# A change to a kernel

A Trainium2 kernel in raw Bass. Each change is traced through the code before it is run; then its result is given, and at the end why.

## The inputs

From the reference program:

~~~python
kernel_name = 'mk_cond_seq_d4_seqx_r8_1734e7'
~~~

The reference program's inputs, by name, type and shape:

~~~text
x: float32 [64, 32, 256]
itok_B_17_1546: int32 [64]
itok_B_1_2: int32 [64]
_lenS: int32 [64]
L0_cond_Wq: float32 [256, 256]
L0_cond_Wk: float32 [256, 256]
L0_cond_Wv: float32 [256, 256]
L0_cond_Wp: float32 [256, 256]
L0_cond_bp: float32 [256]
L0_cond_cW1: float32 [256, 1024]
L0_cond_cb1: float32 [1024]
L0_cond_cW2: float32 [1024, 256]
L0_cond_cb2: float32 [256]
L0_cond_mW1: float32 [512, 1024]
L0_cond_mb1: float32 [1024]
L0_cond_mW2: float32 [1024, 256]
L0_cond_mb2: float32 [256]
L1_cond_W_down: float32 [3, 256, 128]
L1_cond_b_down: float32 [3, 128]
L1_cond_W_up: float32 [3, 128, 256]
L1_cond_b_up: float32 [3, 256]
L1_cond_gamma: float32 [3, 256]
L1_cond_beta: float32 [3, 256]
L2_cond_W_down: float32 [3, 256, 128]
L2_cond_b_down: float32 [3, 128]
L2_cond_W_up: float32 [3, 128, 256]
L2_cond_b_up: float32 [3, 256]
L2_cond_ln_w: float32 [3, 256]
L2_cond_ln_b: float32 [3, 256]
L3_cond_W_down: float32 [3, 256, 128]
L3_cond_b_down: float32 [3, 128]
L3_cond_W_up: float32 [3, 128, 256]
L3_cond_b_up: float32 [3, 256]
L3_cond_ln_w: float32 [3, 256]
L3_cond_ln_b: float32 [3, 256]
~~~

## The kernel

This version passes the check below. Parts that the changes do not touch are left out, as marked.

~~~python
from contextlib import ExitStack
import concourse.bass as bass
from concourse import mybir
F32 = mybir.dt.float32
F32R = mybir.dt.float32r
I32 = mybir.dt.int32
ALU = mybir.AluOpType
ACT = mybir.ActivationFunctionType
AX = mybir.AxisListType
P = 128
B, T, V = 64, 32, 256
H = 4 * V
KD = 128
ROLES, LAYERS = 3, 3
VB = V // P
HB = H // P
Q = P // T
GT = 4
GR = GT * P
GB = GT * Q
NG = B // GB
# ... lines 22 to 24 left out
WIN = P // T
NW = B // WIN
MIXED = (4, 5)
MIXED_AT = MIXED[0] * WIN
MIXED_BATCHES = len(MIXED) * WIN
WAVES = {1: (0, 1, 2, 3), 2: (4, 5, 6, 7), 3: (8, 9, 10, 11), 4: (12, 13)}
LAST = (14, 15)
SLOTS = 4
SPOTS = 14
ROLE_COLS = NW - len(MIXED) + MIXED_BATCHES
# ... lines 35 to 40 left out
EARLY = 3
AW = 2 * V + 1
def build(nc, x, codes, roles, Wq, Wk, Wv, Wp, bp, cW1, cb1, cW2, cb2, mW1, mb1, mW2, mb2, adapters, out):
    x_rows = x.rearrange("b t v -> (b t) v")
    out_rows = out.rearrange("b t v -> (b t) v")
    with ExitStack() as ctx:
        def sb(name, shape, dt=F32, scope=ctx):
            return scope.enter_context(nc.sbuf_tensor(name, shape, dt))
        def sem(name):
            return ctx.enter_context(nc.semaphore(name))
        bank = [ctx.enter_context(nc.psum_tensor(f"bank{i}", [P, GR], F32)) for i in range(8)]
# ... lines 52 to 65 left out
        class Attention:
            def __init__(self, n, banks, scope):
                self.yz = sb(f"yz{n}", [P, VB, GR], scope=scope)
                self.xr = sb(f"xr{n}", [P, GT, V], scope=scope)
                self.pd = sb(f"pd{n}", [P, GT, P], scope=scope)
                self.row_max = sb(f"row_max{n}", [P, GT], scope=scope)
                self.shifted = sb(f"shifted{n}", [P, GT, T], scope=scope)
                self.expd = sb(f"expd{n}", [P, GT, T], scope=scope)
                self.row_sum = sb(f"row_sum{n}", [P, 2, GT], scope=scope)
                self.banks = [bank[b] for b in banks]
# ... lines 76 to 78 left out
        mixed_w = [sb(f"mixed_w{w}", [P, 2, AW]) for w in MIXED]
# ... lines 80 to 111 left out
        class Slot:
            def __init__(self, n):
                self.w = sb(f"adapter_w{n}", [P, 2, AW])
                self.rows = sb(f"adapter_rows{n}", [P, 2, V])
                self.up_bias = sb(f"up_bias{n}", [P, V])
# ... lines 117 to 123 left out
                self.rows_in = sem(f"adapter_rows_in{n}")
# ... lines 125 to 129 left out
                self.stored = sem(f"stored{n}")
        slots = [Slot(n) for n in range(SLOTS)]
# ... lines 132 to 144 left out
        class Last:
            def __init__(self, n, sum_bank, turn_bank):
                self.w = sb(f"last_w{n}", [P, LAYERS, AW])
                self.rows = sb(f"last_rows{n}", [P, LAYERS, 2, V])
                self.up_bias = sb(f"last_up_bias{n}", [P, V])
# ... lines 150 to 169 left out
                self.stored = sem(f"last_stored{n}")
        last = [Last(n, bank[n], bank[(4, 6)[n]]) for n in range(len(LAST))]
        first_y = [bank[0], bank[1]]
# ... lines 173 to 213 left out
        x_in = [sem(f"x_in{g}") for g in range(NG)]
        first_rows_in = [sem(f"first_rows_in{t}") for t in range(GT)]
        half_turned = sem("half_turned")
        half_xT_ready = sem("half_xT_ready")
        half_y_done = sem("half_y_done")
# ... lines 219 to 232 left out
        at_hi_ready = sem("at_hi_ready")
# ... lines 234 to 236 left out
        h_hi_ready = sem("h_hi_ready")
        h_lo_ready = sem("h_lo_ready")
        h_used = sem("h_used")
        cms_copied = sem("cms_copied")
        cms_hi_ready = sem("cms_hi_ready")
        cms_lo_ready = sem("cms_lo_ready")
# ... lines 243 to 250 stand in the diff
        def mm3(pe, o, w_hi_ap, w_lo_ap, r_hi_ap, r_lo_ap, first, last):
            pe.matmul(o, w_hi_ap, r_hi_ap, start=first, stop=False)
            pe.matmul(o, w_lo_ap, r_hi_ap, start=False, stop=False)
            return pe.matmul(o, w_hi_ap, r_lo_ap, start=False, stop=last)
        def linked(engine, counter, base):
# ... lines 256 to 261 left out
        def quarter(q):
            return slice(q * T, (q + 1) * T)
# ... lines 264 to 268 left out
        for n in range(HB - 2):
            core += [("D", n), ("H", n + 2)]
        core += [("D", HB - 2), ("Ha", HB), ("D", HB - 1), ("C", 0), ("Ha", HB + 1), ("Hb", HB), ("Hb", HB + 1)]
        for n in range(HB, 2 * HB - 2):
            core += [("D", n), ("H", n + 2)]
        core += [("D", 2 * HB - 2), ("D", 2 * HB - 1), ("F", 0)]
        ATTENTION = {0: {("H", 10): ("X", 2), ("H", 11): ("Y", 2), ("H", 13): ("S", 2), ("H", 14): ("P", 2),
                         ("H", 15): ("Z", 2)},
                     1: {("H", 2): ("A", 2), ("H", 3): ("B", 2), ("H", 4): ("X", 3), ("H", 5): ("Y", 3),
                         ("H", 6): ("S", 3), ("H", 7): ("P", 3), ("H", 11): ("Z", 3), ("H", 14): ("A", 3),
                         ("H", 15): ("B", 3)}}
        CHUNK_AT = {("H", n): n + 2 for n in range(2, 8)}
        SPOT = {step: n for n, step in enumerate(
            [("H", n) for n in range(2, HB)] + [("Ha", HB + 1)] + [("H", n) for n in range(HB + 2, 2 * HB)] +
            [("D", 2 * HB - 2)])}
        HALF = {step: n for n, step in enumerate(
            [("D", n) for n in range(1, HB - 1)] + [("Hb", HB + 1)] + [("D", n) for n in range(HB + 1, 2 * HB - 2)])}
        def turns(wave, spot):
            return [(w, spot - i) for i, w in enumerate(WAVES.get(wave, ()))]
        def ups(wave, spot):
            return [(w, at // 4) for w, at in turns(wave, spot) if at % 4 == 1 and 0 <= at // 4 < LAYERS]
        def downs(wave, spot):
            return [(w, at // 4) for w, at in turns(wave, spot) if at % 4 == 0 and 0 <= at // 4 < LAYERS]
        def norms(wave, spot):
            return [(w, at // 4) for w, at in turns(wave, spot) if at % 4 == 2 and 0 <= at // 4 < LAYERS]
        def starts(wave, spot):
# ... lines 295 to 304 stand in the diff
                for kind, w, layer in ([("U", *u) for u in ups(wave, spot)] + [("D", *d) for d in downs(wave, spot)] +
# ... lines 306 to 315 stand in the diff
        def slot_of(w):
            return slots[w % SLOTS]
        def w_loads(w, layer):
            return sum(1 for v in range(w % SLOTS, w + 1, SLOTS) if v not in MIXED for n in range(LAYERS)
                       if item(v, n) % 2 == item(w, layer) % 2 and (v < w or n <= layer))
        def row_loads(w, layer):
            return sum((WIN if v in MIXED else 1) * (2 if n == 0 else 1) for v in range(w % SLOTS, w + 1, SLOTS)
                       for n in range(LAYERS) if v < w or n <= layer)
        def batch_w(w, layer, q):
            return slot_of(w).w[:, q, :] if q < 2 else mixed_w[MIXED.index(w)][:, q - 2, :]
        def window_w(w, layer):
            return slot_of(w).w[:, item(w, layer) % 2, :]
        def w_is_in(engine, w, layer):
            if w in MIXED:
                engine.wait_ge(mixed_in[MIXED.index(w)], 16 * WIN * (layer + 1))
            else:
                engine.wait_ge(slot_of(w).w_in[item(w, layer) % 2], 16 * w_loads(w, layer))
        def x1_needed(w):
            return PRIMED + VB * next(n + 1 for n, (first, rows) in enumerate(GROUPS) if (w + 1) * P <= first + rows)
        def result_banks(g, n):
            first = 4 if GROUPS[g][0] >= AHEAD * GR and n < HB else 2
            return bank[first:first + VB]
        def columns(w):
            return slice(w * P, (w + 1) * P)
        def role_col(w):
            return w if w < MIXED[0] else w - len(MIXED) + MIXED_BATCHES
        def store_batches(engine, of_last, quarters):
            tail, n = last[of_last], ROLE_COLS + WIN * of_last
            places = [engine.value_load(role_table[0:1, n + q:n + q + 1], min_val=0, max_val=B - 1) for q in quarters]
            def go():
                engine.wait_ge(tail.x_ready, LAYERS + 1)
                for q, place in zip(quarters, places):
                    engine.dma_start(out[bass.ds(place, 1), :, :].rearrange("b t v -> (b t) v"), tail.x[quarter(q), :])\
                        .then_inc(tail.stored, 16)
# ... lines 350 to 352 left out
        def _(sp):
# ... lines 354 to 356 left out
            for at, n, b in ((CB1, 8, cb1), (MB1, 8, mb1), (BP, 2, bp), (CB2, 2, cb2), (MB2, 2, mb2)):
                sp.dma_start(bias_rows[at:at + n, :], b.rearrange("(j p) -> j p", p=P)).then_inc(bias_in, 16)
            n = 0
            for w, k in ((cW1, 1), (cW2, 4), (mW1, 1), (mW2, 4)):
                rows = w.rearrange("(c k p) m -> c p k m", k=k, p=P)
                for c in range(rows.shape[0]):
# ... lines 363 to 368 stand in the diff
                    sp.dma_start(stage[:, n % STAGES, :].rearrange("p (k m) -> p k m", k=k), rows[c])\
                        .then_inc(stage_in[n % STAGES], 16)
                    n += 1
            assert n == NCHUNK
            for layer, (wd, bd, wu, bu, gamma, beta) in enumerate(adapters):
                sp.dma_start(acol_rows[3 * layer:3 * layer + 3, :], bd).then_inc(adapter_in, 16)
# ... lines 375 to 419 left out
            def window_weights(w, layer):
                slot, k = slot_of(w), item(w, layer)
                if layer == 0:
                    roles_of[w] = ([role(MIXED[0] + WIN * MIXED.index(w) + q) for q in range(WIN)] if w in MIXED
                                   else [role(role_col(w))])
                if w in MIXED:
# ... lines 426 to 428 left out
                    else:
                        sp.wait_ge(filled[6], use["U", w, layer - 1] + 1)
                    for q in range(WIN):
                        load_w(batch_w(w, layer, q), roles_of[w][q], layer, mixed_in[MIXED.index(w)])
                else:
                    if k >= 2:
                        sp.wait_ge(slot.x_ready, k if w - SLOTS in MIXED and layer == 0 else k - 1)
                    load_w(slot.w[:, k % 2, :], roles_of[w][0], layer, slot.w_in[k % 2])
            def window_rows(w, layer):
                slot, k = slot_of(w), item(w, layer)
# ... lines 439 to 441 left out
                if w in MIXED:
                    for q in range(WIN):
                        load_rows(flat[quarter(q), :], roles_of[w][q], layer, T, slot.rows_in)
                        if layer == 0:
                            load_up_bias(slot.up_bias[quarter(q), :], roles_of[w][q], T, slot.rows_in)
                else:
                    load_rows(flat, roles_of[w][0], layer, P, slot.rows_in)
                    if layer == 0:
                        load_up_bias(slot.up_bias[:, :], roles_of[w][0], P, slot.rows_in)
            def last_weights():
                sp.wait_ge(h_used, PRIMED + 2 * HB * (NM - 1) + HB)
                for n, w in enumerate(LAST):
# ... lines 454 to 456 left out
                    load_up_bias(last[n].up_bias[:, :], roles_of[w][0], P, last[n].loaded)
# ... lines 458 to 475 left out
            for tail in last:
                sp.wait_ge(tail.stored, 16 * WIN)
        @block.gpsimd
        def _(pool):
# ... lines 480 to 500 left out
            def gather(g):
                for t in range(GT):
                    pool.indirect_dma_start(out=attention(g).xr[:, t, :], out_offset=None, in_=x_rows,
                                            in_offset=bass.IndirectOffsetOnAxis(ap=row_idx[:, g * GT + t:g * GT + t + 1],
                                                                                axis=0))\
                        .then_inc(x_in[g] if g else first_rows_in[t], 16)
            def store(x_tile, w, counter):
                pool.indirect_dma_start(out=out_rows, out_offset=bass.IndirectOffsetOnAxis(ap=row_idx[:, w:w + 1], axis=0),
                                        in_=x_tile[:, :], in_offset=None,
                                        bounds_check=B * T - 1, oob_is_err=False).then_inc(counter, 16)
# ... lines 511 to 513 left out
            pool.tensor_tensor(brow[:, 0, :], brow[:, 0, :], brow[:, 1, :], ALU.add).then_inc(brow_summed, 1)
# ... lines 515 to 517 left out
            def before(wave, spot):
                for w, layer in norms(wave, spot):
                    if layer == LAYERS - 1:
                        pool.wait_ge(slot_of(w).x_ready, item(w, layer) + 1)
                        store(slot_of(w).x, w, slot_of(w).stored)
            def after(wave, spot):
                for w, layer in ups(wave, spot):
                    slot, k = slot_of(w), item(w, layer)
# ... lines 526 to 541 left out
            for n, slot in enumerate(slots):
                pool.wait_ge(slot.stored, 16 * len(range(n, LAST[0], SLOTS)))
        @block.scalar
        def _(act):
# ... lines 546 to 548 left out
            def turned_weights(n):
                act.wait_ge(wT_turned, n + 1)
                act.activation(wT[:, n, :, :], two(bank[n][:, :]), ACT.Copy).then_inc(wT_copied, 1)
            def folded_weights(n):
                act.wait_ge(folded, n + 1)
                act.activation(fold[:, n, :, :], two(bank[3 - n][:, :]), ACT.Copy).then_inc(fold_ready, 1)
            def chunks(first, last_chunk):
                for c in range(first, last_chunk):
                    act.wait_ge(stage_in[c % STAGES], 16 * (c // STAGES + 1))
                    act.activation(high(slice(c * CHUNK, (c + 1) * CHUNK)), stage[:, c % STAGES, :], ACT.Copy)\
                        .then_inc(chunk_hi, 1)
            def first_half(stage_name, n):
                a, half_rows = attention(0), slice(n * GR // 2, (n + 1) * GR // 2)
                if stage_name == "X":
                    act.wait_ge(half_turned, n + 1)
                    act.activation(xT[:, :, half_rows], two(a.banks[n][:, :]), ACT.Copy).then_inc(half_xT_ready, 1)
                if stage_name == "Y":
                    act.wait_ge(half_y_done, n + 1)
                    act.activation(a.yz[:, :, half_rows], two(first_y[n][:, :]), ACT.Copy).then_inc(half_y_ready, 1)
            def attention_part(stage_name, g):
                a = attention(g)
                if stage_name == "X":
                    act.wait_ge(xT_turned, g)
                    for vb in range(VB):
                        act.activation(xT[:, vb, bass.ts(g, GR)], a.banks[vb][:, :], ACT.Copy).then_inc(xT_ready, 1)
                if stage_name == "Y":
                    act.wait_ge(y_done, g)
                    for vb in range(VB):
                        act.activation(a.yz[:, vb, :], a.banks[vb][:, :], ACT.Copy).then_inc(y_ready, 1)
                if stage_name == "S":
                    act.wait_ge(shifted_ready, g + 1)
                    act.activation(a.expd[:, :, :], a.shifted[:, :, :], ACT.Exp, scale=float(V) ** -0.5)\
                        .then_inc(exp_ready, 1)
                if stage_name == "Z":
                    act.wait_ge(z_done, g + 1)
                    for vb in range(VB):
                        act.activation(a.yz[:, vb, :], a.banks[vb][:, :], ACT.Copy).then_inc(z_ready, 1)
                if stage_name == "B":
                    for vb in range(VB):
                        act.wait_ge(at_done, VB * g + vb + 1)
                        act.activation(at_hi[:, g % 2, vb, :], a.banks[vb][:, :], ACT.Identity,
                                       bias=bias[:, BP + vb:BP + vb + 1]).then_inc(at_hi_ready, 1)
            def part(step, n, g):
                rows = slice(0, GROUPS[g][1])
                if step in ("H", "Hb"):
                    b = (CB1 if n < HB else MB1) + n % HB
                    act.wait_ge(hidden_done, 2 * HB * g + n + 1)
                    act.wait_ge(h_lo_ready, PRIMED + 2 * HB * g + max(n - 1, 0))
                    act.activation(h_full[:, n % 2, rows], bank[n % 2][:, rows], ACT.Gelu, bias=bias[:, b:b + 1])\
                        .then_inc(gelu_done, 1)
                    act.wait_ge(gelu_done, PRIMED + 2 * HB * g + n + 1)
                    act.wait_ge(h_used, PRIMED + 2 * HB * g + max(n - 1, 0))
                    act.activation(h_hi[:, n % 2, rows], h_full[:, n % 2, rows], ACT.Copy).then_inc(h_hi_ready, 1)
                if step == "C":
                    for vb in range(VB):
                        act.wait_ge(cms_copied, VB * g + vb + 1)
                        act.activation(cms_hi[:, vb, rows], cms[:, vb, rows], ACT.Copy).then_inc(cms_hi_ready, 1)
            def after(wave, spot):
                for w, layer in downs(wave, spot):
                    b = bank_of("D", w)
                    act.wait_ge(filled[b], use["D", w, layer] + 1)
# ... lines 610 to 616 stand in the diff
                    if n >= 2:
                        act.wait_ge(filled[6], use["U", *items[n - 2][1:]] + 1)
                    act.activation(window_h[:, n % 2, :], bank[b][:, 0:P], ACT.Gelu,
                                   bias=window_w(w, layer)[:, 2 * V:AW]).then_inc(emptied[b], 1)
# ... lines 621 to 627 stand in the diff
                        for q in range(WIN):
                            ins = act.activation(window_h[:, n % 2, quarter(q)], bank[b][:, quarter(q)], ACT.Gelu,
                                                 bias=batch_w(w, layer, q)[:, 2 * V:AW])
                        ins.then_inc(emptied[b], 1)
                for w, layer in turned(wave, spot):
                    n = order["T", w, layer]
                    act.wait_ge(filled[7], use["T", w, layer] + 1)
                    if n >= 2:
                        read_by = next(t[1:] for t, m in order.items() if t[0] == "T" and m == n - 2)
                        act.wait_ge(filled[bank_of("D", read_by[0])], use["D", *read_by] + 1)
                    act.activation(window_xT[:, n % 2, :, :], two(bank[7][:, 0:V]), ACT.Copy).then_inc(emptied[7], 1)
# ... lines 639 to 648 left out
            folded_weights(0)
            chunks(0, 1)
            folded_weights(1)
            act.wait_ge(bias_turned, 1)
            act.activation(bias[:, :], bank[3][:, 0:22], ACT.Copy).then_inc(bias_ready, 1)
            first_half("X", 0)
# ... lines 655 to 664 stand in the diff
            attention_part("S", 1)
            attention_part("B", 0)
            attention_part("Z", 1)
            for g in range(NM):
                for step in core:
                    part(*step, g)
                    if g == 0 and step == ("H", 1):
                        attention_part("B", 1)
# ... lines 673 to 676 left out
                    if g == 0 and step in CHUNK_AT:
                        chunks(CHUNK_AT[step], CHUNK_AT[step] + 1)
                    if g == 0 and step == ("H", 6):
                        act.wait_ge(acol_turned, 1)
                        act.activation(acol[:, :], bank[6][:, 0:21], ACT.Copy).then_inc(acol_ready, 1)
                    if step in ATTENTION.get(g, {}):
                        attention_part(*ATTENTION[g][step])
# ... lines 684 to 693 left out
        def _(dve):
# ... lines 695 to 710 left out
            link(dve.tensor_tensor(role_t, roles_i[:, :], neg, ALU.add))
# ... lines 712 to 716 left out
            dve.tensor_reduce(counts[:, :], same[:, :, :], AX.X, ALU.add)
# ... lines 718 to 724 left out
            link(dve.tensor_reduce(sums[:, :], parts[:, :, :], AX.X, ALU.add))
            dve.tensor_tensor(own_left, left_upto, left_before, ALU.subtract)
            link(dve.tensor_scalar(pure, all_before, nth, left_upto, ALU.add, ALU.subtract))
            dve.tensor_tensor(is_left, nth, own_left, ALU.is_lt)
            link(dve.tensor_scalar(place, pure, float(MIXED_AT), left_all, ALU.is_ge, ALU.mult))
            link(dve.tensor_tensor(pure, pure, place, ALU.add))
            link(dve.tensor_scalar(place, left_before, nth, float(MIXED_AT), ALU.add, ALU.add))
            link(dve.tensor_tensor(place, place, pure, ALU.subtract))
            link(dve.scalar_tensor_tensor(place, place, is_left, pure, ALU.mult, ALU.add))
# ... lines 734 to 740 left out
            dve.tensor_scalar(row_idx[:, :], bank[7][:, 0:NW], float(T), row_in_batch[:, :],
                              ALU.mult, ALU.add).then_inc(rows_known, 1)
            def sorted_roles():
                dve.wait_ge(sorted_ready, 1)
                dve.tensor_copy(role_table[:, :], bank[6][0:1, B:B + ROLE_COLS + LAST_BATCHES]).then_inc(roles_known, 1)
            def sorted_tables():
                dve.wait_ge(bias_ready, 1)
                for vb in range(VB):
                    ins = dve.tensor_scalar(cms_bias[:, vb, :], bank[6][:, 0:B], feature_id[:, vb:vb + 1],
                                            bias[:, CB2 + vb:CB2 + vb + 1], ALU.is_equal, ALU.add)
                ins.then_inc(tables_ready, 1)
            def down_biases():
# ... lines 753 to 755 left out
                dve.tensor_tensor(dbias[:, ROLES:ROLES * LAYERS], acol[:, ROLES:ROLES * LAYERS],
                                  bank[7][:, 0:ROLES * (LAYERS - 1)], ALU.subtract).then_inc(down_bias_ready, 1)
            def chunks(first, last_chunk):
                for c in range(first, last_chunk):
                    cols = slice(c * CHUNK, (c + 1) * CHUNK)
                    dve.wait_ge(chunk_hi, c + 1)
                    dve.tensor_tensor(low(cols), stage[:, c % STAGES, :], high(cols).bitcast(F32),
                                      ALU.subtract).then_inc(chunk_lo, 1)
            def attention_part(stage_name, g):
                a = attention(g)
                if stage_name == "S":
                    link = linked(dve, softmax_step, SOFTMAX_STEPS * g)
                    dve.wait_ge(scores_done, g + 1)
                    scores = a.banks[0][:, 0:GT * T].rearrange("p (i t) -> p i t", t=T)
                    link(dve.tensor_reduce(a.row_max[:, :], scores, AX.X, ALU.max))
                    dve.tensor_tensor(a.shifted[:, :, :], scores, a.row_max[:, :].unsqueeze(2).to_broadcast([P, GT, T]),
                                      ALU.subtract).then_inc(shifted_ready, 1)
                if stage_name == "P":
                    link = linked(dve, softmax_step, SOFTMAX_STEPS * g + 1)
                    dve.wait_ge(exp_ready, g + 1)
                    link(dve.tensor_reduce(a.row_sum[:, 0, :], a.expd[:, :, :], AX.X, ALU.add))
                    link(dve.reciprocal(a.row_sum[:, 1, :], a.row_sum[:, 0, :]))
                    link(dve.tensor_tensor(a.expd[:, :, :], a.expd[:, :, :],
                                           a.row_sum[:, 1, :].unsqueeze(2).to_broadcast([P, GT, T]), ALU.mult))
                    dve.wait_ge(pd_clear, 2)
                    for q in range(Q):
# ... lines 782 to 789 stand in the diff
            def part(step, n, g):
                first, size = GROUPS[g]
                rows, cols, batches = slice(0, size), slice(first, first + size), slice(first // T, (first + size) // T)
                if step in ("H", "Hb"):
                    dve.wait_ge(h_hi_ready, 2 * HB * g + n + 1)
                    dve.tensor_tensor(h_lo[:, n % 2, rows], h_full[:, n % 2, rows], h_hi[:, n % 2, rows].bitcast(F32),
                                      ALU.subtract).then_inc(h_lo_ready, 1)
                if step == "C":
                    if g == 0:
                        dve.wait_ge(chunk_lo, NCHUNK)
                    dve.wait_ge(h_used, PRIMED + 2 * HB * g + HB)
                    for vb in range(VB):
                        dve.tensor_tensor(
                            cms[:, vb, rows].rearrange("p (b t) -> p b t", t=T),
                            result_banks(g, 0)[vb][:, rows].rearrange("p (b t) -> p b t", t=T),
                            cms_bias[:, vb, batches].unsqueeze(2).to_broadcast([P, size // T, T]), ALU.add)\
                            .then_inc(cms_copied, 1)
# ... lines 807 to 810 left out
                if step == "H" and n - HB - 2 in range(VB):
                    vb = n - HB - 2
                    dve.tensor_tensor(xT[:, vb, cols], xT[:, vb, cols], cms[:, vb, rows], ALU.add).then_inc(base_ready, 1)
                if step == "F":
                    dve.wait_ge(h_used, PRIMED + 2 * HB * (g + 1))
                    dve.wait_ge(base_ready, VB * (g + 1))
                    for vb in range(VB):
                        dve.scalar_tensor_tensor(cms[:, vb, rows], result_banks(g, HB)[vb][:, rows], bias[:, MB2 + vb:MB2 + vb + 1],
                                                 xT[:, vb, cols], ALU.add, ALU.add).then_inc(mod_summed, 1)
                if step == "E":
                    for vb in range(VB):
                        dve.wait_ge(mod_summed, VB * g + vb + 1)
                        dve.tensor_scalar(xT[:, vb, cols], cms[:, vb, rows], 0.0, 1.0, ALU.max, ALU.min)\
                            .then_inc(x1_ready, 1)
            def before(wave, spot):
                for w, layer in norms(wave, spot):
                    slot, k = slot_of(w), item(w, layer)
                    dve.wait_ge(slot.rstd_ready, k + 1)
# ... lines 829 to 841 stand in the diff
                    if layer == 0:
                        dve.wait_ge(emptied[bank_of("S", w)], use["S", w, 0] + 1)
                    else:
                        dve.wait_ge(slot.x_ready, k)
                    dve.tensor_tensor(slot.y[:, :], bank[6][:, 0:V], slot.x[:, :], ALU.add).then_inc(emptied[6], 1)
            def after(wave, spot):
                for w, layer in ups(wave, spot):
                    slot, k = slot_of(w), item(w, layer)
                    dve.wait_ge(emptied[6], use["U", w, layer] + 1)
                    dve.bn_stats(slot.stats[:, :], slot.y[:, :]).then_inc(slot.stats_step, 1)
                    dve.wait_ge(slot.stats_step, 2 * k + 1)
                    dve.bn_aggr(slot.moments[:, :], slot.stats[:, :]).then_inc(slot.stats_step, 1)
                    dve.wait_ge(slot.stats_step, 2 * k + 2)
                    dve.tensor_scalar(slot.var[:, :], slot.moments[:, 1:2], EPS, None, ALU.add).then_inc(slot.var_ready, 1)
# ... lines 856 to 861 stand in the diff
                dve.tensor_tensor(tail.x[:, :], tail.sum_bank[:, 0:V], tail.up_bias[:, :], ALU.add).then_inc(tail.x_ready, 1)
            def last_stats(tail, layer):
                dve.wait_ge(tail.up_done, layer + 1)
                dve.bn_stats(tail.stats[:, :], tail.sum_bank[:, 0:V]).then_inc(tail.stats_step, 1)
            def last_centre(tail, layer):
                dve.wait_ge(tail.stats_step, 2 * layer + 1)
                dve.bn_aggr(tail.moments[:, :], tail.stats[:, :]).then_inc(tail.stats_step, 1)
                dve.wait_ge(tail.stats_step, 2 * layer + 2)
                dve.tensor_scalar(tail.var[:, :], tail.moments[:, 1:2], EPS, None, ALU.add).then_inc(tail.var_ready, 1)
                dve.scalar_tensor_tensor(tail.y[:, :], tail.sum_bank[:, 0:V], tail.moments[:, 0:1],
                                         tail.rows[:, layer, 0, :], ALU.subtract, ALU.mult).then_inc(tail.centred, 1)
            def last_norm(tail, layer):
                dve.wait_ge(tail.centred, layer + 1)
                dve.wait_ge(tail.rstd_ready, layer + 1)
# ... lines 876 to 885 stand in the diff
            attention_part("S", 1)
            attention_part("P", 1)
            attention_part("B", 0)
            for g in range(NM):
                for step in core:
                    if step in SPOT:
# ... lines 892 to 895 left out
                    if g == 0 and step == ("H", 1):
                        attention_part("B", 1)
                    if step in SPOT:
                        after(g, SPOT[step])
                    if g == 0 and step in CHUNK_AT:
                        chunks(CHUNK_AT[step], CHUNK_AT[step] + 1)
                    if g == 0 and step == ("H", 7):
                        down_biases()
                    if step in ATTENTION.get(g, {}):
                        attention_part(*ATTENTION[g][step])
# ... lines 906 to 917 left out
        def _(pe):
            pe.sem_inc(h_used, PRIMED)
            def turn_weights(n):
                pe.wait_ge(raw_in[n], 16)
                for eb in range(VB):
                    for db in range(VB):
                        ins = pe.transpose(bank[n][:, eb * V + db * P:eb * V + (db + 1) * P],
                                           raw[:, n, db, eb * P:(eb + 1) * P], ident[:, :])
                ins.then_inc(wT_turned, 1)
            def fold_weights(n, lhs, rhs):
                for db in range(VB):
                    for eb in range(VB):
                        ins = pe.matmul(bank[3 - n][:, db * V:(db + 1) * V], lhs[:, eb, db * P:(db + 1) * P],
# ... lines 931 to 936 left out
            for q in range(Q):
                ins = pe.matmul(bank[7][quarter(q), 0:NW], own_id[0:B, quarter(q)], onehot[:, q:B:Q],
# ... lines 939 to 941 left out
            pe.matmul(bank[6][:, 0:B], code_rep[:, :], onehot[:, :], start=True, stop=True)
            ends = MIXED_AT + MIXED_BATCHES
            for at, cols in ((0, slice(0, MIXED_AT, WIN)), (MIXED[0], slice(MIXED_AT, ends)),
                             (MIXED[0] + MIXED_BATCHES, slice(ends, B, WIN))):
                n = len(range(B)[cols])
                pe.matmul(bank[6][0:1, B + at:B + at + n], rk[:, 1, B:B + 1], onehot[:, cols], start=True, stop=True)
            pe.matmul(bank[6][0:1, B + ROLE_COLS:B + ROLE_COLS + LAST_BATCHES], own_id[0:B, 0:1], onehot[:, B - LAST_BATCHES:B],
# ... lines 949 to 951 left out
            def first_half(stage_name, n):
                a, half_rows = attention(0), slice(n * GR // 2, (n + 1) * GR // 2)
                if stage_name == "X":
                    for i in range(n * GT // 2, (n + 1) * GT // 2):
                        pe.wait_ge(first_rows_in[i], 16)
                        for vb in range(VB):
                            at = vb * GR // 2 + i % (GT // 2) * P
# ... lines 959 to 961 left out
                if stage_name == "Y":
# ... lines 963 to 967 left out
                    ins.then_inc(half_y_done, 1)
            def attention_part(stage_name, g):
                a, first = attention(g), g * GR
                if stage_name == "X":
                    pe.wait_ge(x_in[g], 16 * GT)
                    if g == 1:
                        pe.wait_ge(tables_ready, 1)
                    if g > 1:
                        pe.wait_ge(at_hi_ready, VB * (1 if g == 2 else 3))
                        pe.wait_ge(at_lo_ready, VB * (1 if g == 2 else 3))
                    for vb in range(VB):
                        for i in range(GT):
# ... lines 980 to 989 left out
                if stage_name == "S":
# ... lines 991 to 994 left out
                    for i in range(GT):
                        for k in range(VB):
                            for q in range(Q):
                                at = i * P + q * T
                                ins = pe.matmul(a.banks[0][quarter(q), i * T:(i + 1) * T], a.yz[:, k, at:at + T],
                                                xT[:, k, bass.ds(first + at, T)], start=(k == 0), stop=(k == VB - 1))
                    ins.then_inc(scores_done, 1)
                if stage_name == "Z":
                    pe.wait_ge(pd_ready, g + 1)
                    for vb in range(VB):
                        for i in range(GT):
# ... lines 1006 to 1015 left out
            def down_biases():
                pe.wait_ge(acol_ready, 1)
                for layer in range(1, LAYERS):
                    for r in range(ROLES):
                        at = ROLES * (layer - 1) + r
                        for k in range(VB):
                            c = 9 + VB * at + k
                            ins = pe.matmul(bank[7][:, at:at + 1], prep_w[:, at, k * KD:(k + 1) * KD],
                                            acol[:, c:c + 1], start=(k == 0), stop=(k == VB - 1))
                ins.then_inc(down_bias_done, 1)
            def part(step, n, g):
                first, size = GROUPS[g]
                rows, own, ring = slice(0, size), slice(first % GR, first % GR + size), first // GR % 2
                if step in ("H", "Ha", "Hb"):
                    w, j = (CW1, n) if n < HB else (MW1, n - HB)
                    k_all = VB if n < HB else 2 * VB
                    ks = range(VB) if step == "Ha" else range(VB, 2 * VB) if step == "Hb" else range(k_all)
                    if step != "Hb":
                        pe.wait_ge(gelu_done, PRIMED + 2 * HB * g + max(n - 1, 0))
                    if n == 0:
                        pe.wait_ge(at_hi_ready, VB * (first // GR + 1))
                        pe.wait_ge(at_lo_ready, VB * (first // GR + 1))
                    if g == 0 and n in (0, HB):
                        pe.wait_ge(chunk_lo, 2 if n == 0 else 8)
                    o = bank[n % 2][:, rows]
                    if n == HB and step == "Hb":
# ... lines 1042 to 1059 left out
                if step == "D":
                    w, j = (CW2, n) if n < HB else (MW2, n - HB)
                    pe.wait_ge(h_hi_ready, 2 * HB * g + n + 1)
                    results = result_banks(g, n)
                    if n in (0, HB):
                        if result_banks(g, 0)[0] is result_banks(g, HB)[0]:
                            if n == HB:
                                pe.wait_ge(cms_copied, VB * (g + 1))
                            elif g > 0:
# ... lines 1069 to 1077 stand in the diff
                        cols = slice(w + j * V + ob * P, w + j * V + (ob + 1) * P)
                        pe.matmul(results[ob][:, rows], high(cols), h_hi[:, n % 2, rows], start=(j == 0), stop=False)
                        pe.matmul(results[ob][:, rows], low(cols), h_hi[:, n % 2, rows], start=False, stop=False)
                    pe.wait_ge(h_lo_ready, PRIMED + 2 * HB * g + n + 1)
                    for ob in range(VB):
                        cols = slice(w + j * V + ob * P, w + j * V + (ob + 1) * P)
                        ins = pe.matmul(results[ob][:, rows], high(cols), h_lo[:, n % 2, rows], start=False,
                                        stop=(j == HB - 1))
# ... lines 1086 to 1093 stand in the diff
                        for q in range(WIN):
                            ins = pe.matmul(bank[6][quarter(q), 0:V], window_h[:, n % 2, quarter(q)],
                                            batch_w(w, layer, q)[:, V:2 * V], start=True, stop=True)
                    else:
                        ins = pe.matmul(bank[6][:, 0:V], window_h[:, n % 2, :], window_w(w, layer)[:, V:2 * V],
                                        start=True, stop=True)
                    ins.then_inc(filled[6], 1)
                for w, layer in downs(wave, spot):
                    b = bank_of("D", w)
# ... lines 1103 to 1105 left out
                    else:
                        pe.wait_ge(emptied[7], use["T", w, layer] + 1)
                    if use["D", w, layer]:
                        pe.wait_ge(emptied[b], use["D", w, layer])
                    for vb in range(VB):
                        rows = (xT[:, vb, columns(w)] if layer == 0
                                else window_xT[:, order["T", w, layer] % 2, vb, :])
                        down = slice(vb * KD, (vb + 1) * KD)
                        if w in MIXED:
                            for q in range(WIN):
                                ins = pe.matmul(bank[b][quarter(q), 0:KD], rows[:, quarter(q)], batch_w(w, layer, q)[:, down],
                                                start=(vb == 0), stop=(vb == VB - 1))
                        else:
                            ins = pe.matmul(bank[b][:, 0:P], window_w(w, layer)[:, down], rows,
                                            start=(vb == 0), stop=(vb == VB - 1))
                    ins.then_inc(filled[b], 1)
# ... lines 1122 to 1132 stand in the diff
                        ins = pe.transpose(bank[b][:, vb * P:(vb + 1) * P], xT[:, vb, columns(w)], ident[:, :])
                    ins.then_inc(filled[b], 1)
                for w, layer in turned(wave, spot):
                    slot, k = slot_of(w), item(w, layer - 1)
                    pe.wait_ge(slot.x_ready, k + 1)
                    if use["T", w, layer]:
                        pe.wait_ge(emptied[7], use["T", w, layer])
                    for vb in range(VB):
                        ins = pe.transpose(bank[7][:, vb * P:(vb + 1) * P], slot.x[:, vb * P:(vb + 1) * P], ident[:, :])
                    ins.then_inc(filled[7], 1)
# ... lines 1143 to 1173 left out
            pe.wait_ge(raw_in[3], 16)
            fold_weights(1, wT[:, 2], raw[:, 3])
            pe.wait_ge(bias_in, 16 * 5)
            pe.wait_ge(fold_ready, 1)
            pe.transpose(bank[3][:, 0:22], bias_rows[:, :], ident[0:22, 0:22]).then_inc(bias_turned, 1)
            first_half("X", 0)
# ... lines 1180 to 1187 stand in the diff
            pe.wait_ge(fold_ready, 2)
            attention_part("A", 0)
            attention_part("Z", 1)
            for g in range(NM):
                for step in core:
                    part(*step, g)
                    if g == 0 and step == ("H", 1):
                        attention_part("A", 1)
# ... lines 1196 to 1199 left out
                    if g == 0 and step == ("H", 6):
                        pe.wait_ge(at_hi_ready, VB * AHEAD)
                        pe.wait_ge(at_lo_ready, VB * AHEAD)
                        pe.wait_ge(adapter_in, 16 * ADAPTER_DMAS)
                        pe.transpose(bank[6][:, 0:21], acol_rows[:, :], ident[0:21, 0:21]).then_inc(acol_turned, 1)
                    if g == 0 and step == ("H", 7):
                        down_biases()
                    if step in ATTENTION.get(g, {}):
                        attention_part(*ATTENTION[g][step])
            pe.wait_ge(x1_ready, PRIMED + VB * NM)
            pe.wait_ge(gelu_done, PRIMED + 2 * HB * NM)
            pe.wait_ge(cms_copied, VB * NM)
            pe.wait_ge(emptied[6], used[6])
# ... lines 1213 to 1234 left out
def kernel(**inputs):
# ... lines 1236 to 1241 left out
    def declare(name):
        a = _np.ascontiguousarray(inputs[name])
        arrays[f"in_{name}"] = a
        return nc.dram_tensor(f"in_{name}", a.shape, _mybir.dt.from_np(a.dtype), kind="ExternalInput").ap()
    args = [declare(n) for n in _INS]
    adapters = [[declare(n) for n in names] for names in _INS_ADAPTERS]
    out = nc.dram_tensor("out_0", (64, 32, 256), _mybir.dt.float32, kind="ExternalOutput").ap()
# ... lines 1249 to 1251 left out
~~~

## The check

Each version is built for the chip and then run in the instruction-level simulator with its race detector on. The run must end, and the outputs must be finite and agree with the reference within bounds. A version can fail by a data race, a semaphore race, a deadlock, NaN or inf, wrong values, a read of memory that it has not written, or a refusal by the build. The simulator fills memory that was never written with NaN and refuses most reads of bytes that still belong to an earlier tile. The race detector takes semaphore waits and drains, with what follows from them, as order. Queue order serves between TensorE's matmuls and transposes, except in the row-tile case below; on another engine it does not order a compute instruction's write after an earlier compute instruction's read, whatever the distance. It also counts as data races, when nothing orders them, two engines on one PSUM bank and 32-partition quadrant, reads included; two matmuls from different row tiles of one tiling mode into one bank and quadrant; and two Pool instructions in which different Q7 cores both read or both write the same 16 partitions, the cores being counted from each operand's start partition. A wait on an engine's compute instruction covers its earlier compute instructions. Most reads of SBUF or PSUM bytes last written under another tensor's name are refused, padding included.

## Change 1, to the kernel above

~~~diff
--- before.py
+++ after.py
@@ -243,8 +243,8 @@
         base_ready = sem("base_ready")
         mod_summed = sem("mod_summed")
         x1_ready = sem("x1_ready")
-        filled = {b: sem(f"filled{b}") for b in (6, 7)}
-        emptied = {b: sem(f"emptied{b}") for b in (6, 7)}
+        filled = {b: sem(f"filled{b}") for b in (2, 3, 5, 6, 7)}
+        emptied = {b: sem(f"emptied{b}") for b in (2, 3, 5, 6, 7)}
         mixed_in = [sem(f"mixed_in{w}") for w in MIXED]
         stage_in = [sem(f"stage_in{s}") for s in range(STAGES)]
         block = ctx.enter_context(nc.Block())
@@ -295,10 +295,15 @@
             return [w for w, at in turns(wave, spot) if at == 0]
         def turned(wave, spot):
             return [(w, at // 4 + 1) for w, at in turns(wave, spot) if at % 4 == 3 and 1 <= at // 4 + 1 < LAYERS]
-        def bank_of(kind, w):
-            return {"U": 6, "T": 7, "S": 6, "D": 7, "M": 7}[kind]
+        def bank_of(kind, w, layer=0):
+            if kind == "S" and w >= SLOTS:
+                return 2
+            if kind == "M":
+                return 3 if w % SLOTS + 4 * layer < HB - 2 else 5
+            return {"U": 6, "T": 7, "S": 6, "D": 7}[kind]
         use, order = {}, {}
         used = {b: 0 for b in filled}
+        used_after = {}
         kinds = {k: 0 for k in "UDMST"}
         for wave in WAVES:
             for spot in range(SPOTS):
@@ -306,10 +311,11 @@
                                        [("M", *d) for d in downs(wave, spot) if d[0] in MIXED] +
                                        [("S", w, 0) for w in starts(wave, spot)] +
                                        [("T", *t) for t in turned(wave, spot)]):
-                    use[kind, w, layer] = used[bank_of(kind, w)]
+                    use[kind, w, layer] = used[bank_of(kind, w, layer)]
                     order[kind, w, layer] = kinds[kind]
-                    used[bank_of(kind, w)] += 1
+                    used[bank_of(kind, w, layer)] += 1
                     kinds[kind] += 1
+            used_after[wave] = dict(used)
         items = sorted((n, w, layer) for (kind, w, layer), n in order.items() if kind == "D")
         def item(w, layer):
             return LAYERS * (w // SLOTS) + layer
@@ -363,6 +369,7 @@
                     if n == EARLY:
                         for t in range(GT):
                             sp.wait_ge(first_rows_in[t], 16)
+                    if n == EARLY + 1:
                         sp.wait_ge(x_in[1], 16 * GT)
                     if n >= STAGES:
                         sp.wait_ge(chunk_lo, n - STAGES + 1)
@@ -610,7 +617,7 @@
                     if w in MIXED:
                         if order["M", w, layer]:
                             read_by = next(m[1:] for m, n in order.items() if m[0] == "M" and n == order["M", w, layer] - 1)
-                            act.wait_ge(filled[b], use["M", *read_by] + 1)
+                            act.wait_ge(filled[bank_of("M", *read_by)], use["M", *read_by] + 1)
                         act.activation(hidden_rows[:, :], bank[b][:, 0:KD], ACT.Copy).then_inc(emptied[b], 1)
                         continue
                     n = order["D", w, layer]
@@ -621,7 +628,7 @@
             def half(wave, spot):
                 for w, layer in downs(wave, spot):
                     if w in MIXED:
-                        b, n = bank_of("M", w), order["D", w, layer]
+                        b, n = bank_of("M", w, layer), order["D", w, layer]
                         act.wait_ge(filled[b], use["M", w, layer] + 1)
                         if n >= 2:
                             act.wait_ge(filled[6], use["U", *items[n - 2][1:]] + 1)
@@ -655,10 +662,10 @@
             first_half("X", 1)
             chunks(1, 2)
             first_half("Y", 0)
+            chunks(2, 3)
             first_half("Y", 1)
-            chunks(2, 3)
+            attention_part("X", 1)
             attention_part("S", 0)
-            attention_part("X", 1)
             chunks(3, 4)
             attention_part("Y", 1)
             attention_part("Z", 0)
@@ -782,8 +789,8 @@
                         ins = dve.transpose(a.pd[quarter(q), :, quarter(q)], a.expd[quarter(q), :, :])
                     ins.then_inc(pd_ready, 1)
                 if stage_name == "B":
-                    dve.wait_ge(at_hi_ready, VB * (g + 1))
-                    for vb in range(VB):
+                    for vb in range(VB):
+                        dve.wait_ge(at_hi_ready, VB * g + vb + 1)
                         dve.scalar_tensor_tensor(at_lo[:, g % 2, vb, :], a.banks[vb][:, :], bias[:, BP + vb:BP + vb + 1],
                                                  at_hi[:, g % 2, vb, :].bitcast(F32), ALU.add, ALU.subtract)\
                             .then_inc(at_lo_ready, 1)
@@ -829,13 +836,6 @@
                     dve.wait_ge(slot.centred, k + 1)
                     dve.scalar_tensor_tensor(slot.x[:, :], slot.y[:, :], slot.rstd[:, :], slot.rows[:, 1, :],
                                              ALU.mult, ALU.add).then_inc(slot.x_ready, 1)
-                for w in starts(wave, spot - 1):
-                    slot, b = slot_of(w), bank_of("S", w)
-                    dve.wait_ge(slot.rows_in, 16 * row_loads(w, 0))
-                    dve.wait_ge(filled[b], use["S", w, 0] + 1)
-                    if w >= SLOTS:
-                        dve.wait_ge(slot.stored, 16 * (w // SLOTS))
-                    dve.tensor_tensor(slot.x[:, :], bank[b][:, 0:V], slot.up_bias[:, :], ALU.add).then_inc(emptied[b], 1)
                 for w, layer in ups(wave, spot):
                     slot, k = slot_of(w), item(w, layer)
                     dve.wait_ge(filled[6], use["U", w, layer] + 1)
@@ -856,6 +856,13 @@
                     dve.wait_ge(slot.rows_in, 16 * row_loads(w, layer))
                     dve.scalar_tensor_tensor(slot.y[:, :], slot.y[:, :], slot.moments[:, 0:1], slot.rows[:, 0, :],
                                              ALU.subtract, ALU.mult).then_inc(slot.centred, 1)
+                for w in starts(wave, spot):
+                    slot, b = slot_of(w), bank_of("S", w)
+                    dve.wait_ge(slot.rows_in, 16 * row_loads(w, 0))
+                    dve.wait_ge(filled[b], use["S", w, 0] + 1)
+                    if w >= SLOTS:
+                        dve.wait_ge(slot.stored, 16 * (w // SLOTS))
+                    dve.tensor_tensor(slot.x[:, :], bank[b][:, 0:V], slot.up_bias[:, :], ALU.add).then_inc(emptied[b], 1)
             def last_sum(tail):
                 dve.wait_ge(tail.loaded, 16 * 3)
                 dve.wait_ge(tail.turned, 1)
@@ -876,10 +883,9 @@
                 dve.scalar_tensor_tensor(tail.x[:, :], tail.y[:, :], tail.rstd[:, :], tail.rows[:, layer, 1, :],
                                          ALU.mult, ALU.add).then_inc(tail.x_ready, 1)
             sorted_roles()
-            dve.wait_ge(first_rows_in[GT - 2], 16)
-            chunks(0, 2)
             sorted_tables()
-            chunks(2, 3)
+            dve.wait_ge(x_in[1], 16 * 2)
+            chunks(0, 3)
             attention_part("S", 0)
             attention_part("P", 0)
             chunks(3, 4)
@@ -1069,9 +1075,14 @@
                                 pe.wait_ge(mod_summed, VB * g)
                         elif n == HB:
                             pe.wait_ge(mod_summed, VB * g)
+                            for b in (2, 3):
+                                if used_after[g][b]:
+                                    pe.wait_ge(emptied[b], used_after[g][b])
                         else:
                             pe.wait_ge(at_lo_ready, VB * NG)
                             pe.wait_ge(cms_copied, VB * g)
+                            if used_after[g - 1][5]:
+                                pe.wait_ge(emptied[5], used_after[g - 1][5])
                     if g == 0 and n in (0, HB):
                         pe.wait_ge(chunk_lo, 4 if n == 0 else NCHUNK)
                     for ob in range(VB):
@@ -1086,8 +1097,11 @@
                     ins.then_inc(h_used, 1)
             def after(wave, spot):
                 for w, layer in ups(wave, spot):
-                    n, b = order["U", w, layer], bank_of("D", w)
-                    pe.wait_ge(emptied[b], use["M" if w in MIXED else "D", w, layer] + 1)
+                    n = order["U", w, layer]
+                    if w in MIXED:
+                        pe.wait_ge(emptied[bank_of("M", w, layer)], use["M", w, layer] + 1)
+                    else:
+                        pe.wait_ge(emptied[bank_of("D", w)], use["D", w, layer] + 1)
                     if use["U", w, layer]:
                         pe.wait_ge(emptied[6], use["U", w, layer])
                     if w in MIXED:
@@ -1122,11 +1136,19 @@
             def half(wave, spot):
                 for w, layer in downs(wave, spot):
                     if w in MIXED:
-                        b = bank_of("M", w)
-                        pe.wait_ge(emptied[b], use["M", w, layer])
+                        b = bank_of("M", w, layer)
+                        if b == 3:
+                            pe.wait_ge(mod_summed, VB * wave)
+                        else:
+                            pe.wait_ge(cms_copied, VB * (wave + 1))
+                        pe.wait_ge(emptied[bank_of("D", w)], use["D", w, layer] + 1)
+                        if use["M", w, layer]:
+                            pe.wait_ge(emptied[b], use["M", w, layer])
                         pe.transpose(bank[b][:, 0:P], hidden_rows[:, :], ident[:, :]).then_inc(filled[b], 1)
                 for w in starts(wave, spot):
                     b = bank_of("S", w)
+                    if b == 2:
+                        pe.wait_ge(mod_summed, VB * wave)
                     if use["S", w, 0]:
                         pe.wait_ge(emptied[b], use["S", w, 0])
                     for vb in range(VB):
@@ -1180,8 +1202,8 @@
             first_half("X", 1)
             first_half("Y", 0)
             first_half("Y", 1)
+            attention_part("X", 1)
             attention_part("S", 0)
-            attention_part("X", 1)
             attention_part("Y", 1)
             attention_part("Z", 0)
             attention_part("S", 1)
~~~

### Trace

1. The hunks in order.
 - `filled`/`emptied` gain banks 2, 3, 5.
 - `bank_of` takes a layer: S for w >= 4 goes to bank 2, M to bank 3 or 5.
 - `use`, `used` and `used_after` follow.
 - SP: the `x_in[1]` wait moves from chunk EARLY to EARLY+1.
 - Scalar: two `bank_of("M", ...)` edits; prologue reorder (chunk 2 before Y half 1, X1 before S0).
 - Vector: "B" waits per vb; `starts` moves from `before(spot+1)` to the end of `after(spot)`; prologue drops the `first_rows_in[GT - 2]` wait and puts `x_in[1] >= 32` in front of chunks 0..2.
 - TensorE: new waits in "D", U and `half`; X1 before S0.

2. Where do M and S land in time? HB = 1024/128 = 8. M exists for w = 4, 5 in wave 2, with w % 4 = 0, 1. Spot w%4 + 4*layer is 0, 1 (layer 0), 4, 5 (layer 1), 8, 9 (layer 2). The test `< HB - 2` = 6 puts the first four on bank 3 and the last two on bank 5. HALF numbers D1..D6 as 0..5, Hb(9) as 6, D9 as 7, D10 as 8, D11 as 9. Bank 3 is therefore used in the first half of the core and bank 5 in the second. S at spots 0..3 falls on D1..D4.

3. Does "D" write those banks then? `result_banks` gives banks 4, 5 when `GROUPS[g][0] >= AHEAD * GR` and n < 8, else 2, 3. AHEAD and GROUPS are in left-out lines. The step-("H", 6) wait `VB * AHEAD`, met when only attentions 0 and 1 have run, bounds AHEAD by 2, and waves of four windows fit groups of 512 rows. Group 2 then starts at 1024 and uses banks 4, 5 for n < 8, so 2, 3 are free in the first half and 5 in the second.

4. Are the hand-overs closed? Bank 3 M and bank 2 S wait `mod_summed >= VB * wave`: F of group wave-1 has read banks 2 and 3. Bank 5 M waits `cms_copied >= VB * (wave + 1)`, so C of this group has read bank 5. Back again: D at n = 8 waits `emptied[2]` and `emptied[3]` up to `used_after[g]`; the next group's D at n = 0 waits `emptied[5]` up to `used_after[g - 1]`. That branch is reached for g >= 2, so keys 1..4 suffice. The PSUM page warns that engines collide by bank and quadrant, and these waits separate every printed pair.

5. Counts for w = 4, layers 0 to 2: bank 3 holds uses 0 (w4,l0), 1 (w5,l0), 2 (w4,l1), 3 (w5,l1); bank 5 holds 0, 1. The scalar wait for the earlier M now reads `filled[bank_of("M", *read_by)]`, with read_by a (w, layer) pair: for (w4,l2) it is bank 3, use 3, value 4. It matches. `hidden_rows` used to be ordered by bank 7's count; the new `emptied[bank_of("D", w)] >= use + 1` in `half` orders the copy before the transpose. U in a mixed window waits on M's own bank.

6. Does the moved `starts` stall? Vector at H2 runs `after(0)` and waits `filled[b]` for S at spot 0, issued by TensorE around D1. D1 needs `h_hi_ready` for H1 and `h_lo_ready` for H1, both made before Vector's H2. TensorE therefore arrives. In wave 1, bank 6 uses are S0 = 0, U0 = 1, S1 = 2; U0 waits `emptied[6] >= 1`, raised in Vector's `after(0)`, before `before(1)` waits for U0. For w = 4, `stored >= 16` comes from wave 1's store of window 0. The order closes without a cycle.

7. "B" per vb: at g = 0, `at_hi_ready >= 1` lets Vector read bank vb 0 while Scalar reads vb 1. These are different banks, and the `at_hi` plane read is the one just written.

8. Prologue cycle? Scalar: Y0, chunk 2, Y1, X1, S0. TensorE: Y0, Y1, X1, S0. TensorE's X1 needs `tables_ready`, which Vector raises in `sorted_tables`, before its new wait. Vector then needs `chunk_hi` up to 3, from Scalar after Y0. Vector S0 needs `scores_done` from TensorE, after X1, and Scalar S0 follows. The printed waits give no cycle.

9. Who raises `x_in[1]`? In `gather(1)` the Pool issues four `indirect_dma_start`, each `.then_inc(x_in[g] if g else first_rows_in[t], 16)`, one after another in the loop with no wait between. The total is 64. TensorE waits for `16 * GT` = 64 and SP for 64: only the full sum meets those. The new Vector line is `dve.wait_ge(x_in[1], 16 * 2)`, a threshold of 32 while four DMAs may be in flight.

10. Can different increments meet 32? The Trainium skill's DMA page states that the 16 engines post +1 each and finish independently, and that two DMAs in flight sharing a semaphore let a wait pass from a mixture of their parts. 32 may be tiles 0 and 1, or half of all four. Same-queue issue does not order completions. The removed wait stood on `first_rows_in[GT - 2]`, a semaphore with one DMA, so its 16 had one meaning.

11. Does it matter that Vector reads no gathered row after it? `chunks(0, 3)` takes its data through `chunk_hi`, so the values stay right and there is no data race here. The wait is for pacing only. The check nevertheless counts a wait that different increments can meet, whether or not data hangs on it. No later line makes the first two gathers distinct from the others.

12. Weighing: banks 2, 3, 5, the moved `starts` and the prologue close on printed waits, with AHEAD and GROUPS inferred. The remaining fault is the partial threshold on `x_in[1]`, present on every schedule, and met early. The forecast is a semaphore race at `dve.wait_ge(x_in[1], 16 * 2)`. The doubt is whether the detector treats gathers of one Pool queue as ordered.

Verdict before the run: it fails with a semaphore race (chance of passing: 30 in 100).

### Result

The version failed with a semaphore race.

~~~text
SemaphoreRace: DVE (I-2522) waits for semaphore $199 x_in1 >= 32, which can be met by Pool (I-1344) (incremented it to 16), Pool (I-1347) (incremented it to 32) and also by Pool (I-1350) (incremented it to 48), Pool (I-1353) (incremented it to 64): on hardware the wait may pass after either.
~~~

## Trying a fix

Steps 9 and 10 found this: I-1344, I-1347, I-1350 and I-1353 are the four gathers of `gather(1)`, and DVE's I-2522 accepts 32 of their 64. A threshold of `16 * GT`, as TensorE and SP use, counts all four.

~~~diff
--- before.py
+++ after.py
@@ -885,5 +885,5 @@
             sorted_roles()
             sorted_tables()
-            dve.wait_ge(x_in[1], 16 * 2)
+            dve.wait_ge(x_in[1], 16 * GT)
             chunks(0, 3)
             attention_part("S", 0)
~~~

At 64 no increment is left over, so the wait has one meaning. The four gathers are issued with no wait between them, so the larger count adds no dependency inside the loop; TensorE's X1, which Vector's S0 follows, already needs 64. The bank 2, 3 and 5 hand-overs and left-out lines could still hide a second fault, but the printed waits close, so a pass is likely. Chance of passing: 87 in 100.

The patched version passed the check.

The run confirms that a threshold of `16 * GT` ends the race. It was not run on a chip. The patch cures the fault and keeps the rest of the change, but orders more than the data need: it gives up letting Vector start `chunks(0, 3)` before all four gathers have landed. The bank 2, 3 and 5 hand-overs, the moved `starts` and the prologue order passed only together, so none is proven alone.

## Why change 1 failed

A wait for at least a count is ambiguous when an increment outside the count can meet it in place of one counted and is ordered neither after the wait nor after the increments counted. That rule decides the case; the Trainium skill's DMA page gives its ground, that completion increments of DMAs in flight can mix. Before the change, Vector waited on `first_rows_in[GT - 2]`, which a single gather raises, so no such surplus existed.

On a chip the wait could indeed pass early, but in the printed code nothing after it reads group 1's rows on its strength: `chunks(0, 3)` waits `chunk_hi` for its data. The wait only paces Vector, so early passage would not spoil values; no chip run was made.

The trace in hindsight. The forecast was right, and steps 9 and 10 decided it. Step 11 rightly separated the checker's objection from any damage to data. Steps 3 and 4 rested on the left-out AHEAD and GROUPS. The result settles the doubt of step 12: gathers issued one after another on the Pool queue are not taken as ordered completions.

To carry over. When a wait counts fewer than all the increments of its semaphore, check that each increment it does not count is ordered after the wait or after the increments it counts. Where several DMAs are in flight on one semaphore with no such order, a partial multiple of 16 does not identify which of them have landed, and the check refuses the wait even when it serves only for pacing.
